# A change to a kernel

A Trainium2 kernel in raw Bass. Each change is traced through the code before it is run; then its result is given, and at the end why.

## The inputs

From the reference program:

~~~python
kernel_name = 'mk_gnn_preln_d2_gnn_r8_53ac95'
~~~

The reference program's inputs, by name, type and shape:

~~~text
x: float32 [6250, 256]
src: int32 [206250]
dst: int32 [206250]
edge_attr_64: float32 [206250, 64]
L0_gnn_W1: float32 [320, 512]
L0_gnn_b1: float32 [512]
L0_gnn_W2: float32 [512, 256]
L0_gnn_b2: float32 [256]
L1_gnn_w_neigh: float32 [256, 256]
L1_gnn_w_self: float32 [256, 256]
L1_gnn_b_self: float32 [256]
~~~

## The kernel

This version passes the check below. Parts that the changes do not touch are left out, as marked.

~~~python
from contextlib import ExitStack
import numpy as np
import concourse.bass as bass
from concourse import mybir
from concourse.alu_op_type import AluOpType as ALU
ACT = mybir.ActivationFunctionType
AX = mybir.AxisListType
F32 = mybir.dt.float32
F16 = mybir.dt.float16
BF16 = mybir.dt.bfloat16
I32 = mybir.dt.int32
U32 = mybir.dt.uint32
P = 128
def gnn_kernel(nc, x, src, dst, edges, w1, b1, w2, b2, wneighT, wselfT, bself, out):
    N, D = x.shape
# ... lines 16 to 19 left out
    CH = 8
    GE = CH * P
    G = -(-E // GE)
# ... lines 23 to 26 left out
    T = 2 * (-(-N // (2 * P)))
    NP = T * P
    TF = N // P
    REST = N - TF * P
    TN = TF + 1
    U = T // 2
    WIN = 48
    NW = -(-N // WIN)
    SLOTS = 6
    PARTS = 3
    FULL = G // SLOTS
    TAIL = G - FULL * SLOTS
    LAG = PARTS - 1
    H0 = 2, 2 + U
    XL = 8
    XPARTS = TF // XL
    SPAN = 4
    READY = 15
    AHEAD = 2
    EVEN = 64
    BODIES = (FULL - H0[0]) // SPAN
    REMAIN = G - (H0[0] + BODIES * SPAN) * SLOTS
    BESIDE = BODIES
    NEED = -(-4 * P // (SPAN * SLOTS))
    LIMIT = NEED, 4 * P - NEED * (SLOTS * H0[0] + READY - LAG)
    NM = 2 * P
    SL = P
    CB = NP // 2 // P
    CT = P // 2
    KEYS = 2 * TN
    SC = 8
    ST = CT // SC
    BC = SC // 2
    KB = 5
# ... lines 61 to 67 stand in the diff
    GC = 9
    GR = 2 * (P // GW) * GC
    WS = P // GW
# ... lines 71 to 84 stand in the diff
        order.append(t - 1)
        order += [DT + g for g in range(GT) if finish[g] == t]
    place = {t: m for m, t in enumerate(order)}
    KEY0 = U // 2 - NK
    NOKEY = 1024.0
    SCALE = 2048.0
# ... lines 91 to 97 stand in the diff
        def sb(name, shape, dt):
            return ctx.enter_context(nc.sbuf_tensor(name, shape, dt))
        def sem(name):
            return ctx.enter_context(nc.semaphore(name))
        def sems(name, n=2):
            return [sem(f"{name}{q}") for q in range(n)]
        table = nc.dram_tensor("h1_table", (NP, 2 * D), F16).ap()
        xr = sb("xr", [P, T, D], F32)
        hreg = sb("hreg", [P, T, D], F32)
        h0T = hreg[:, :, :].rearrange("p t (h n) -> p t h n", h=DH)
        htab = hreg[:, :, :].rearrange("p t d -> p (t d)").bitcast(F16).rearrange("p (t d) -> p t d", t=T)
        sumT = hreg[:, :, :].rearrange("p t d -> p (t d)").rearrange("p (h n) -> p h n", h=DH)
        areg = sb("areg", [P, NP], F32)
        acc = areg
        unreached = areg[:, P * TN:P * T]
        adj = areg[:, :].bitcast(BF16)[:, 0:2 * P * TN].rearrange("p (q n h) -> p q n h", q=2, n=P)
        rs1 = sb("rs1", [P, T], F32)
        nm1 = sb("nm1", [P, T], F32)
        cntN = sb("cntN", [P, T], F32)
        invT = sb("invT", [P, T], F32)
        wide = sb("wide", [P, 5 * HID + 2 * GB * SL + max(G * CH, RING * WS * D - 5 * HID - 2 * GB * SL, 2 * KB * SL)], F32)
        relT = wide[:, 5 * HID + 2 * GB * SL:5 * HID + 2 * GB * SL + G * CH].rearrange("p (g c) -> p g c", c=CH)
        base = sb("base", [1, G], I32)
        flag = sb("flag", [1, 2], I32)
        kreg = sb("kreg", [P, 2, DB, SL], I32)
        pairs16 = kreg[:, :, :, :].rearrange("p k b s -> p (k b s)").bitcast(F16).rearrange(
            "p (k j d) -> p k j d", k=2, d=2)
        w1a = wide[:, 0:HID]
        w1b = wide[:, HID:3 * HID].rearrange("p (h n) -> p h n", h=DH)
        w2s = wide[:, 3 * HID:5 * HID].rearrange("p (h n) -> p h n", h=HB)
        gidx = wide[:, 5 * HID:5 * HID + 2 * GB * SL].bitcast(I32).rearrange("p (k b s) -> p k b s", k=2, b=GB)
        gidxf = wide[:, 5 * HID:5 * HID + 2 * GB * SL].rearrange("p (k b s) -> p k b s", k=2, b=GB)
        near = wide[:, 0:RING * WS * D].bitcast(F16).rearrange("p (r w d) -> p r w d", r=RING, d=2 * D)
        wns = sb("wns", [P, DH, D], F32)
        wss = sb("wss", [P, DH, D], F32)
        b1T = sb("b1T", [P, HB], F32)
        b2bc = sb("b2bc", [P, D], F32)
        bsbc = sb("bsbc", [P, D], F32)
        ident = sb("ident", [P, P], F32)
        ident16 = sb("ident16", [P, P], F16)
        ones = sb("ones", [P, P], F32)
        iota = sb("iota", [P, WIN], F32)
# ... lines 140 to 145 stand in the diff
        gchunki = sb("gchunki", [GR, 1], I32)
        gnode0 = sb("gnode0", [GR, GB], F32)
        gstart = sb("gstart", [GR, GB], U32)
        gshift = sb("gshift", [GR, GB], F32)
        oreg = sb("oreg", [P, 2, BW], F32)
        more = sb("more", [P, 2, BW], F16)
        hbuf = sb("hbuf", [P, 2, 2, D], F32)
        hids = sb("hids", [P, 2, HB, NM], F32)
        deg = sb("deg", [FE, NM], F32)
        h0buf = sb("h0buf", [P, 2, D], F32)
        aggn = sb("aggn", [P, 2, NM], F32)
        st6 = sb("st6", [P, 2, 2, 6], F32)
        mv = sb("mv", [P, 2, 2, 2], F32)
        ve = sb("ve", [P, 2, 2], F32)
        sd = sb("sd", [P, 2, 2], F32)
        rsq = sb("rsq", [P, 2, 2], F32)
        nmq = sb("nmq", [P, 2, 2], F32)
        epst = sb("epst", [P, 1], F32)
        ln0 = sb("ln0", [P, 6, T], F32)
        viol = sb("viol", [P, 11], F32)
        limit = sb("limit", [P, 2], F32)
        noplace = sb("noplace", [P, NK + 1], F32)
        wstart = sb("wstart", [P, 1], F32)
        relw = sb("relw", [P, CH], F32)
        tot = sb("tot", [T, 1], F32)
        totb = sb("totb", [T, CB], F32)
        startu = sb("startu", [P, DB], U32)
        key, away = oreg[:, 0, 0:KB * SL], oreg[:, 1, 0:KB * SL]
        wspace = wide[:, 5 * HID + 2 * GB * SL:]
        khi = wspace[:, 0:KB * SL].bitcast(I32)
        key16 = [wspace[:, KB * SL:2 * KB * SL].bitcast(F16)[:, 0:KB * SL], more[:, 0, 0:KB * SL]]
        lo16 = [wspace[:, KB * SL:2 * KB * SL].bitcast(F16)[:, KB * SL:2 * KB * SL], more[:, 1, 0:KB * SL]]
# ... lines 178 to 180 left out
        onekey = [h[:, SC * P:SC * (P + KEYS)].rearrange("p (c k) -> p c k", c=SC) for h in h16]
# ... lines 182 to 187 left out
        onenear = neigh16[:, 0:RING * WS * GW].rearrange("p (r w n) -> p r w n", r=RING, n=GW)
        nearkey = neigh16[:, BW:BW + GB * GR]
        nearsrc = aggn[:, :, :].rearrange("p q n -> p (q n)").bitcast(U32)[:, 0:GB * GR]
# ... lines 191 to 196 left out
        ones_top = ones[:, :].bitcast(BF16).rearrange("p (n d) -> p n d", d=2)[:, 0:FE, 1]
# ... lines 198 to 213 left out
        bank = [cpl[0][:, 0, :], cpl[0][:, 1, :], cpl[1][:, 0, :], cpl[1][:, 1, :]]
# ... lines 215 to 245 left out
        s_startp = sem("s_startp")
# ... lines 247 to 271 left out
        s_dense = sem("s_dense")
# ... lines 273 to 285 left out
        s_out = sems("s_out_", 3)
# ... lines 287 to 321 left out
        def nodes_of(part):
            return part * XL, (part + 1) * XL if part < XPARTS - 1 else T
# ... lines 324 to 343 left out
        def mask_repeated(pool, v):
            return pool.affine_select(out=v, in_=v, compare_op=ALU.is_ge, fill=-NOKEY * 8, base=-REPEATED,
                                      pattern=[[1, CH]] + [[0, 2]] * (len(v.shape) - 2), channel_multiplier=CH)
# ... lines 347 to 352 left out
        def _(sp):
# ... lines 354 to 389 left out
                        load_slots((SPAN - 1) * (part - AHEAD) + i + 1)
                    load_x(part)
                loop(sp, load_slots, (SPAN - 1) * (XPARTS - AHEAD) + 1, FULL)
                for q in range(TAIL - 1):
                    load(FULL, q)
                load(FULL, TAIL - 1, last_edge_rows)
            with sp.Else():
                for part in range(AHEAD, XPARTS):
                    load_x(part)
                def load_any(g, rows_of=None):
                    sp.wait_ge(a_group, g)
                    sp.dma_start(edg[:, 0, :, :].rearrange("p c f -> p (c f)"),
                                 edge_rows(g) if rows_of is None else rows_of).then_inc(a_edges, 16)
                loop(sp, load_any, 1, GF)
                load_any(GF, last_edge_rows)
            def store_h1(i, q):
                u = 2 * i + q
                sp.wait_ge(s_tab[q], i + 1)
                sp.dma_start(table[bass.ds(2 * u * P, 2 * P), :].rearrange("(t p) d -> p t d", p=P),
                             htab[:, bass.ds(2 * u, 2), :]).then_inc(n_table, 16)
            def store_two(i):
                store_h1(i, 0)
                store_h1(i, 1)
            loop(sp, store_two, 0, U // 2)
            store_h1(U // 2, 0)
            with sp.If(in_places(sp)):
                def result(t, m, q, n=P):
                    sp.wait_ge(s_res, m + 1)
# ... lines 418 to 424 stand in the diff
                sp.wait_ge(s_adj, ST)
                load_index_table(sp, raw1i[:, 0], n_raw, dst)
                load_index_table(sp, raw1i[:, 1], n_raw, src)
                def any_result(t, n=P):
                    sp.wait_ge(n_res, t + 1)
                    sp.dma_start(out[bass.ds(t * P, n), :], hbuf[0:n, 0, 0, :]).then_inc(n_out, 16)
                loop(sp, any_result, 0, TF)
                any_result(TF, REST)
                sp.wait_ge(n_out, 16 * TN)
        @block.gpsimd
        def _(pool):
            pool.memset(xr[:, TF:T, :], 0.0).then_inc(s_zero, 1)
            pool.memset(viol[:, :], 0.0)
            pool.memset(epst[:, :], EPS)
            pool.memset(ident[:, :], 0.0)
# ... lines 440 to 445 stand in the diff
                      allow_small_or_imprecise_dtypes=True)
            pool.iota(limit[:, :], pattern=[[LIMIT[0] * P, 2]], base=LIMIT[1], channel_multiplier=LIMIT[0],
                      allow_small_or_imprecise_dtypes=True)
            pool.iota(node0[:, :], pattern=[[2 * P, DB]], base=0, channel_multiplier=2,
# ... lines 450 to 456 stand in the diff
                               base=0, pattern=[[-1, P]], channel_multiplier=1)
            pool.drain()
            pool.tensor_copy(ident16[:, :], ident[:, :])
            for k in range(2):
                pool.affine_select(out=below[:, k, :], in_=below[:, k, :], compare_op=ALU.is_ge, fill=1.0,
                                   base=k * P, pattern=[[-2, P]], channel_multiplier=1)
                pool.affine_select(out=below_windows[:, k, :].rearrange("p (t c w) -> p t c w", t=2, c=GC),
# ... lines 464 to 469 stand in the diff
            pool.wait_ge(s_idx_act, CH)
            mask_repeated(pool, relP[:, GF, :, :]).then_inc(s_masked, 1)
            def add_b2(u):
                pool.wait_ge(s_h0, 2 * u + 2)
                v = xr[:, bass.ds(2 * u, 2), :]
                pool.tensor_tensor(v, v, b2bc[:, :].unsqueeze(1).broadcast_to([P, 2, D]), ALU.add).then_inc(s_b2, 1)
            with pool.If(in_windows(pool)):
                pool.wait_ge(s_w, 9 * 16)
                loop(pool, add_b2, 0, U)
            with pool.Else():
                pool.wait_ge(a_trc, CH)
                mask_repeated(pool, dstT0[:, GF, :]).then_inc(s_masked, 1)
                pool.wait_ge(s_w, 9 * 16)
                loop(pool, add_b2, 0, U)
            pool.wait_ge(s_start, 1)
            for b in range(DB):
                for k, v in enumerate((dst, src)):
                    pool.indirect_dma_start(kreg[:, k, b, :], None, v.rearrange("(e a) -> e a", a=1),
                                            bass.IndirectOffsetOnAxis(ap=startu[:, b:b + 1], axis=0)).then_inc(s_places, 16)
                if b % KB in PAUSES:
                    pool.wait_ge(s_places, 16 * 2 * (b + 1))
            for b in range(GB):
                for k, v in enumerate((dst, src)):
                    pool.indirect_dma_start(gidx[0:GR, k, b, :], None, v.rearrange("(e a) -> e a", a=1),
                                            bass.IndirectOffsetOnAxis(ap=gstart[:, b:b + 1], axis=0)).then_inc(s_near, 16)
            with pool.If(in_places(pool)):
                pool.wait_ge(n_table, 16 * U)
                pool.wait_ge(s_nearsrc, 1)
                for k in range(GT * GC * WS):
                    n, w = k // WS, k % WS
                    if w == 0 and n >= RING:
                        pool.wait_ge(s_burst, n - RING + 1)
                    pool.wait_ge(s_cplp, ST + 1 + fetch_step[k])
# ... lines 503 to 505 left out
            with pool.Else():
                pool.wait_ge(n_trc, 2 * CH)
                mask_repeated(pool, dstT1[:, GF, :]).then_inc(s_masked, 2)
                def any_group(n):
                    pool.wait_ge(n_table, 16 * U)
# ... lines 511 to 516 left out
        def _(act):
# ... lines 518 to 580 left out
            with act.If(in_windows(act)):
                def span(k):
                    begun, due = k >= 1, k >= 2
                    us = [u for u in range(SPAN * k, SPAN * (k + 1)) if u < U]
# ... lines 585 to 618 left out
            with act.Else():
# ... lines 620 to 630 left out
                loop(act, both_h0, 1, U)
# ... lines 632 to 643 left out
            def copy_keys(n):
                act.wait_ge(s_keytr, n + 1)
                act.activation(pairs16[:, 0, bass.ds(n * KB * P, KB * P), :],
                               bank16[:, 0:KB * P].unsqueeze(2).broadcast_to([P, KB * P, 2]), ACT.Copy).then_inc(s_keyT, 1)
            def copy_places(n):
                act.wait_ge(s_lotr, n + 1)
                act.activation(pairs16[:, 1, bass.ds(n * KB * P, KB * P), :],
                               bank16[:, 0:KB * P].unsqueeze(2).broadcast_to([P, KB * P, 2]), ACT.Copy).then_inc(s_loT, 1)
# ... lines 652 to 671 left out
            for n in range(NK - 1):
                layer0(KEY0 + n, n)
            hidden(U // 2 - 1, 0, own=1)
            hidden(U // 2 - 1, 1, own=1)
            copy_keys(NK - 1)
            for q in range(2):
                sd_of(U // 2 - 1, q)
            copy_places(NK - 1)
            hidden(U // 2, 0, own=2)
            hidden(U // 2, 1, own=2)
            def copy_counts(t, par, s):
                act.wait_ge(s_cplp, t * ST + s + 1)
                step = adj[:, par, :, :].rearrange("p n h -> p (n h)")[:, s * SC * KEYS:(s + 1) * SC * KEYS]
                act.activation(step.rearrange("p (a k) -> p a k", a=2),
                               cpl[s % 2][:, :, 0:BC * KEYS], ACT.Copy).then_inc(s_adj, 1)
# ... lines 687 to 696 left out
            for s in range(ST):
                if s < 2:
                    h1(U // 2 - 1, s)
                if s == 4:
                    sd_of(U // 2, 0)
                    h1(U // 2, 0)
                copy_counts(0, 0, s)
            act.wait_ge(s_tab[0], U // 2 + 1)
            act.wait_ge(s_tab[1], U // 2)
            with act.If(in_places(act)):
                for t in range(DT):
                    if t < DT - 1 and t > 0:
                        act.wait_ge(s_dense, t)
                    ends = [g for g in range(GT) if finish[g] == t]
                    for s in range(ST):
                        if t < DT - 1:
                            copy_counts(t + 1, (t + 1) % 2, s)
                        if t > 0 and s == 1:
                            h1_tile(t - 1, place[t - 1])
                        if t > 0 and s == 3:
                            copy_transposed(place[t - 1])
                        for g in ends:
                            if s == 4:
                                h1_tile(DT + g, place[DT + g])
                            if s == 5:
                                copy_transposed(place[DT + g])
                h1_tile(DT - 1, place[DT - 1])
                copy_transposed(place[DT - 1])
            with act.Else():
# ... lines 726 to 739 left out
                loop(act, self_part, 1, TN)
# ... lines 741 to 753 left out
                loop(act, copy_sums, 1, TN)
        @block.tensor
        def _(pe):
# ... lines 757 to 832 left out
            def complete_counts():
                pe.wait_ge(s_h0T, U)
# ... lines 835 to 886 left out
            with pe.Else():
# ... lines 888 to 894 left out
                loop(pe, h0tr, 1, U)
# ... lines 896 to 899 left out
                        else:
                            pe.wait_ge(s_edges[0], 16)
                        pe.wait_ge(a_oneh, g * NW + w + 1)
                        edge_sums(bank[0], 0).then_inc(a_sum, 1)
                any_group(0)
                loop(pe, any_group, 1, G)
                pe.wait_ge(s_w, 9 * 16)
                def any_layer0(i):
                    for part, *which in parts.values():
                        part(i, *which)
                any_layer0(0)
                loop(pe, any_layer0, 1, BESIDE)
                complete_counts()
            def part_hidden(k, b):
                for q in range(2):
                    hidden(BESIDE, k, b, q)
            part_hidden(0, 0)
            part_hidden(0, 1)
            pe.wait_ge(s_acc, 1)
            counts_by_node(4 * (BESIDE + 1), T).then_inc(s_cntp, 1)
            part_hidden(1, 0)
            pe.wait_ge(s_cnt, 1)
            pe.transpose(bank[1][0:T, 0:P], cntN[:, :], ident[:, :]).then_inc(s_cntT, 1)
            for k in range(2):
                pe.matmul(bank[0][:, 0:CB], below[:, k, :], cntN[:, :].rearrange("p (b k) -> p k b", k=2)[:, k, :],
                          start=(k == 0), stop=False)
            part_hidden(1, 1)
            pe.wait_ge(s_totb, 1)
# ... lines 928 to 935 stand in the diff
                    pe.wait_ge(s_keyT, n + 1)
                elif later(n):
                    pe.wait_ge(s_loT, n)
                for j in range(KB):
                    ins = pe.transpose(bank16[:, j * P:(j + 1) * P], v[:, j * SL:(j + 1) * SL], ident16[:, :])
                ins.then_inc(done, 1)
            def inverses(i):
                if i == BESIDE + 1:
                    pe.wait_ge(s_inv, 1)
                    pe.wait_ge(s_start, 1)
                else:
                    pe.wait_ge(s_agg[0], i)
                    pe.wait_ge(s_agg[1], i)
                for k in range(min(4, T - 4 * i)):
                    ins = pe.transpose(bank[0][:, k * P:(k + 1) * P], invT[:, 4 * i + k:4 * i + k + 1].broadcast_to([P, P]),
                                       ident[:, :])
                ins.then_inc(s_invp, 1)
            def layer0(i, n=None):
                all_hidden(i)
                inverses(i + 1)
                all_outer(i, 0)
                if n is not None:
                    key_transposes(n, key16[n % 2], s_keytr)
                all_outer(i, 1)
                if n is not None:
                    key_transposes(n, lo16[n % 2], s_lotr)
            inverses(BESIDE + 1)
            for q in range(2):
# ... lines 964 to 966 left out
            for n in range(NK):
                layer0(KEY0 + n, n)
            def near_transposes():
                pe.wait_ge(s_x1[1], U // 2)
                pe.wait_ge(s_hids[0], 2 * (U // 2) + 2)
                pe.wait_ge(s_nearin, 1)
                for k, o in enumerate((bank[7], bank[5])):
                    for b in range(GB):
                        ins = pe.transpose(o[:, b * GR:(b + 1) * GR], gidxf[0:GR, k, b, :], ident[0:GR, 0:GR])
                ins.then_inc(s_neartr, 1)
            def count_noplace():
                pe.wait_ge(s_x1[0], U // 2 + 1)
                pe.wait_ge(s_nopl, 1)
                pe.matmul(bank[6][0:1, 0:NK + 1], ones[:, 0:1], noplace[:, :], start=True, stop=True).then_inc(s_noplp, 1)
            def couples(t, s):
                n = t * ST + s
                pe.wait_ge(s_one, n + 1)
                if isinstance(n, int) and n < 2:
                    pe.wait_ge(s_loT, NK)
# ... lines 986 to 988 left out
                for c in range(SC):
                    ins = pe.matmul(cpl[q][:, c // BC, (c % BC) * KEYS:(c % BC + 1) * KEYS], onesrc[q][:, c, :],
                                    onekey[q][:, c, :], start=True, stop=True)
                ins.then_inc(s_cplp, 1)
            def dense(t, par, h0_, h1_):
                for h in range(h0_, h1_):
                    ins = pe.matmul(bank[4 + par], adj[:, par, :, h], htab[:, h, :], start=(h == 0), stop=(h == TN - 1))
# ... lines 996 to 1012 left out
            def near_sums(n):
                c, r = n % GC, n % RING
                if c == 0 and n > 0:
                    pe.wait_ge(s_res, place[DT + n // GC - 1] + 1)
                pe.wait_ge(s_rows[r], 16 * WS * (n // RING + 1))
                pe.wait_ge(s_onenear, n + 1)
                for w in range(WS):
                    ins = pe.matmul(bank[7][w * GW:(w + 1) * GW, :], onenear[:, r, w, :], near[:, r, w, :],
                                    start=(c == 0), stop=(c == GC - 1))
                ins.then_inc(s_burst, 1)
            all_hidden(U // 2, own=2)
            for s in range(ST):
                couples(0, s)
                if s == 1:
                    all_outer(U // 2, 0)
# ... lines 1028 to 1030 left out
            with pe.If(in_places(pe)):
                cut = [TN * s // ST for s in range(ST + 1)]
                for t in range(DT):
                    par = t % 2
                    pe.wait_ge(s_adj, t * ST + ST)
                    if t < 2:
                        pe.wait_ge(s_nearsrc, 1)
                    else:
                        pe.wait_ge(s_res, place[t - 2] + 1)
                    ends = [g for g in range(GT) if finish[g] == t]
                    for s in range(ST):
                        if t < DT - 1:
                            couples(t + 1, s)
                        if t == 0 and s == 5:
                            pe.wait_ge(s_tab[1], U // 2)
                            pe.wait_ge(s_tab[0], U // 2 + 1)
                        ins = dense(t, par, cut[s], cut[s + 1])
                        if s == ST - 1:
                            ins.then_inc(s_dense, 1)
                        if t > 0 and s == 2:
                            transposes(place[t - 1])
                        if t > 0 and s == 4:
                            products(place[t - 1], bank[5 - par])
                        for g in ends:
                            if s == 5:
                                transposes(place[DT + g])
                            if s == 6:
                                products(place[DT + g], bank[7])
                        for n, at in enumerate(quad_step):
                            if at == t * ST + s:
                                near_sums(n)
                transposes(place[DT - 1])
                products(place[DT - 1], bank[4 + (DT - 1) % 2])
            with pe.Else():
                pe.wait_ge(s_adj, ST)
# ... lines 1066 to 1087 left out
                loop(pe, self_part, 1, TN)
# ... lines 1089 to 1110 left out
                loop(pe, neigh, 1, TN)
        @block.vector
        def _(dve):
# ... lines 1114 to 1128 left out
            dve.tensor_scalar(viol[:, 6:7], viol[:, 2:3], viol[:, 4:5], -1.0, ALU.min, ALU.mult)
# ... lines 1130 to 1135 left out
            dve.tensor_copy(base[0:1, :], bank[6][0:1, 0:G]).then_inc(s_base, 1)
# ... lines 1137 to 1140 left out
            def layernorm0(part):
# ... lines 1142 to 1145 left out
                dve.tensor_tensor(ln0[:, 5, lo:hi], ln0[:, 4, lo:hi], ln0[:, 1, lo:hi], ALU.mult).then_inc(s_ln0, 1)
            def add_window(into, start, part):
                v = into[..., bass.ds(start, WIN)]
                return dve.tensor_tensor(v, v, part, ALU.add)
            def in_window(o, rel):
                return dve.tensor_tensor(o, iota[:, :].unsqueeze(1).broadcast_to([P, CH, WIN]),
# ... lines 1152 to 1157 left out
            def mean_edges(i, q):
# ... lines 1159 to 1161 left out
                dve.tensor_tensor(aggn[q * FE:(q + 1) * FE, q, :], acc[0:FE, bass.ds((2 * i + q) * NM, NM)], deg[:, :],
                                  ALU.mult).then_inc(s_agg[q], 1)
            def add_x(i, q):
# ... lines 1165 to 1167 left out
                dve.tensor_tensor(v, v, bank[6 + q][:, :].rearrange("p (t d) -> p t d", t=2), ALU.add).then_inc(s_x1[q], 1)
# ... lines 1169 to 1173 left out
            def variance(i, q):
# ... lines 1175 to 1178 left out
                dve.tensor_scalar(ve[:, q, :], mv[:, q, :, 1], EPS, None, ALU.add).then_inc(s_var1[q], 1)
# ... lines 1180 to 1183 left out
            def ln1(i, q):
# ... lines 1185 to 1187 left out
                dve.tensor_scalar(rsq[:, q, :], sd[:, q, :], SCALE, None, ALU.mult)
                dve.scalar_tensor_tensor(nmq[:, q, :], mv[:, q, :, 0], -SCALE, sd[:, q, :], ALU.mult,
                                         ALU.mult).then_inc(s_ln1[q], 1)
# ... lines 1191 to 1200 left out
            def keys(n):
                frm = kreg[:, 1, bass.ds(n * KB, KB), :].rearrange("p b s -> p (b s)")
                dve.wait_ge(s_places, 16 * 2 * KB * (n + 1))
# ... lines 1204 to 1206 left out
                dve.tensor_tensor(key.rearrange("p (b s) -> p b s", b=KB), kreg[:, 0, bass.ds(n * KB, KB), :],
                                  node0[:, bass.ds(n * KB, KB)].unsqueeze(2).broadcast_to([P, KB, SL]), ALU.subtract)
                dve.tensor_scalar(khi, frm, 7, None, ALU.arith_shift_right)
                dve.drain()
                dve.scalar_tensor_tensor(away, key, -1.0, key, ALU.add, ALU.mult)
                dve.scalar_tensor_tensor(lo16[n % 2], khi, -float(P), frm, ALU.mult, ALU.add)
                dve.scalar_tensor_tensor(key, key, float(TN), khi, ALU.mult, ALU.add)
                dve.drain()
                dve.tensor_scalar(away, away, 0.5, NOKEY, ALU.is_gt, ALU.mult)
                dve.drain()
                dve.tensor_reduce(noplace[:, bass.ds(n, 1)], away, AX.X, ALU.add)
                dve.scalar_tensor_tensor(key16[n % 2], key, NOKEY, away, ALU.min, ALU.max).then_inc(s_keys, 1)
            def mean_by(i, q):
                dve.wait_ge(s_invp, i - BESIDE)
                dve.wait_ge(s_hidp[q], 2 * i)
                dve.tensor_tensor(aggn[q * FE:(q + 1) * FE, q, :], acc[0:FE, (2 * i + q) * NM:(2 * i + q + 1) * NM],
                                  bank[0][0:FE, q * NM:(q + 1) * NM], ALU.mult).then_inc(s_agg[q], 1)
# ... lines 1224 to 1240 left out
            with dve.If(in_windows(dve)):
                def prepare(i, q):
                    in_window(oneh[:, q % PARTS, :, :], tile_pairs(relP, SLOTS * i + q)[:, :, 0]).then_inc(s_oneh[q], 1)
                def start_of(i, q):
                    return dve.value_load(base[0:1, bass.ds(SLOTS * i + q, 1)], min_val=0, max_val=N - 1)
                def add(i, q, start=None):
# ... lines 1247 to 1259 left out
                def step(i, q, between=()):
# ... lines 1261 to 1265 left out
                    if due:
                        add(*due, start)
# ... lines 1268 to 1275 left out
                def span(k, size=SPAN * SLOTS):
                    for j in range(SPAN * SLOTS):
                        between = [(part, k - back, *which) for at, back, part, *which in parts if at == j and k >= back]
                        if j == 6 and k + 1 < XPARTS:
                            between.append((layernorm0, k + 1))
# ... lines 1281 to 1288 left out
                for q in range(TAIL - LAG, TAIL):
                    add(FULL, q)
                dve.drain()
                dve.nop().then_inc(s_acc, 1)
            with dve.Else():
                dve.wait_ge(s_base, 1)
                for part in range(XPARTS):
                    layernorm0(part)
                dve.wait_ge(s_masked, 2)
                def any_group(g):
                    dve.memset(wstart[:, :], 0.0)
                    dve.drain()
                    with dve.Fori(0, NW) as w:
                        dve.tensor_scalar(relw[:, :], tile_of(dstT0, g), wstart[:, 0:1], None, ALU.subtract)
                        dve.drain()
                        dve.tensor_scalar(wstart[:, :], wstart[:, :], float(WIN), None, ALU.add)
                        in_window(oneh[:, 0, :, :], relw[:, :]).then_inc(a_oneh, 1)
                        dve.wait_ge(a_sum, g * NW + w + 1)
                        add_window(acc[:, :], w * WIN, bank[0][:, 0:WIN])
                        dve.drain()
                    dve.nop().then_inc(a_group, 1)
                any_group(0)
                loop(dve, any_group, 1, G)
                all_means(0, 0)
                all_means(0, 1)
                layer0(0)
                loop(dve, layer0, 1, BESIDE - 1)
                all_means(BESIDE, 0)
                all_means(BESIDE, 1)
                x1_stats(BESIDE - 1, 0)
                dve.drain()
                dve.nop().then_inc(s_acc, 1)
            dve.wait_ge(s_cntp, 1)
            dve.tensor_copy(cntN[:, :], bank[3][:, 0:T]).then_inc(s_cnt, 1)
            dve.wait_ge(s_cntT, 1)
# ... lines 1324 to 1329 stand in the diff
            dve.drain()
            dve.tensor_copy(gchunk[:, 0:1], gchunki[:, :])
            dve.drain()
            dve.tensor_scalar(gchunk[:, 1:2], gchunk[:, 0:1], float(GC), None, ALU.is_ge)
            dve.drain()
            dve.scalar_tensor_tensor(gchunk[:, 2:3], gchunk[:, 1:2], -float(GC), gchunk[:, 0:1], ALU.mult, ALU.add)
            dve.scalar_tensor_tensor(gchunk[:, 3:4], gchunk[:, 1:2], -1.0, gchunk[:, 0:1], ALU.mult, ALU.add)
            dve.drain()
            dve.tensor_scalar(gchunk[:, 2:3], gchunk[:, 2:3], float(SL), None, ALU.mult)
            dve.tensor_scalar(gchunk[:, 3:4], gchunk[:, 3:4], -float(P), None, ALU.mult)
            dve.tensor_scalar(gchunk[:, 4:5], gchunk[:, 1:2], 0.0, None, ALU.mult)
            dve.drain()
            dve.tensor_scalar(gnode0[:, :], gnode0[:, :], gchunk[:, 3:4], None, ALU.add)
            dve.wait_ge(s_startp, 1)
            dve.tensor_scalar(gstart[:, :], bank[1][0:GR, 0:GB], gchunk[:, 2:3], float(E - SL), ALU.add, ALU.min)
            dve.tensor_scalar(gshift[:, :], bank[1][0:GR, 0:GB], gchunk[:, 2:3], float(E - SL), ALU.add, ALU.subtract)
            dve.tensor_scalar(startu[:, :], bank[0][:, 0:DB], float(E - SL), None, ALU.min).then_inc(s_start, 1)
            ln1(BESIDE - 1, 0)
            x1_stats(BESIDE - 1, 1)
            low_part(BESIDE - 1, 0)
            ln1(BESIDE - 1, 1)
            low_part(BESIDE - 1, 1)
            for n in range(NK):
                layer0(BESIDE + n, n, means=mean_by)
            def twice(n, k):
                return pairs16[:, k, bass.ds(n * SC, SC), :]
            def one_hots(t, s):
                n = t * ST + s
                q = s % 2
                if not isinstance(n, int) or n >= 2:
                    dve.wait_ge(s_cplp, n - 1)
                for o, k, size in ((onesrc, 1, P), (onekey, 0, KEYS)):
                    ins = dve.tensor_tensor(o[q].rearrange("p c (v d) -> p c v d", d=2),
                                            iota16[:, 0:size].rearrange("p (v d) -> p v d", d=2).unsqueeze(1)
                                            .broadcast_to([P, SC, size // 2, 2]),
                                            twice(n, k).unsqueeze(2).broadcast_to([P, SC, size // 2, 2]), ALU.is_equal)
                ins.then_inc(s_one, 1)
            def near_in():
                dve.wait_ge(s_near, 16 * 2 * GB)
                late = [spare[0:GR, b * SL:(b + 1) * SL] for b in range(GB - 1)] + [unreached[0:GR, 0:SL]]
                dve.drain()
                for b in range(GB):
                    dve.tensor_scalar(late[b], iota16[0:GR, :], gshift[:, b:b + 1], -NOKEY * 8, ALU.is_lt, ALU.mult)
                dve.tensor_copy(gidxf[0:GR, 1, :, :], gidx[0:GR, 1, :, :])
                dve.drain()
                for b in range(GB):
                    ins = dve.scalar_tensor_tensor(gidxf[0:GR, 0, b, :], gidx[0:GR, 0, b, :], gnode0[:, b:b + 1],
                                                   late[b], ALU.subtract, ALU.add)
                ins.then_inc(s_nearin, 1)
            def near_out():
                dve.wait_ge(s_neartr, 1)
                dve.tensor_copy(nearkey, bank[7][:, 0:GB * GR])
                dve.tensor_scalar(nearsrc, bank[5][:, 0:GB * GR], 0.0, None, ALU.max).then_inc(s_nearsrc, 1)
                dve.drain()
                out_of = spare[:, 0:GB * GR]
                dve.scalar_tensor_tensor(out_of, nearkey, 1.0 - GW, nearkey, ALU.add, ALU.mult)
                dve.drain()
# ... lines 1387 to 1392 stand in the diff
            mean_by(last, 0)
            dve.wait_ge(s_loT, 1)
            dve.wait_ge(s_keys, NK)
            one_hots(0, 0)
            x1_stats(last - 1, 0)
            x1_stats(last - 1, 1)
            ln1(last - 1, 0)
            ln1(last - 1, 1)
            one_hots(0, 1)
            near_in()
            one_hots(0, 2)
            low_part(last - 1, 0)
            one_hots(0, 3)
            x1_stats(last, 0)
            ln1(last, 0)
            one_hots(0, 4)
            low_part(last - 1, 1)
            near_out()
            for s in range(5, ST):
                one_hots(0, s)
            low_part(last, 0)
            dve.wait_ge(s_loT, NK)
            dve.wait_ge(s_noplp, 1)
            dve.tensor_reduce(viol[0:1, 1:2], bank[6][0:1, 0:NK + 1], AX.X, ALU.add)
            dve.drain()
            dve.tensor_scalar(flag[0:1, 1:2], viol[0:1, 1:2], NOKEY * (P * (DB * SL + GB * GR) - E), 1.0, ALU.not_equal,
                              ALU.mult).then_inc(s_flag1, 1)
            with dve.If(in_places(dve)):
                def sum_parts(t, m, done, count, frm):
                    dve.wait_ge(done, count)
                    if later(m):
                        dve.wait_ge(s_trp, m)
                    inv = invT[:, bass.ds(t, 1)]
                    dve.tensor_scalar(sumN[:, :], frm[:, 0:D], inv, None, ALU.mult)
                    dve.drain()
                    dve.scalar_tensor_tensor(sumN[:, :], frm[:, D:2 * D], inv, sumN[:, :], ALU.mult,
                                             ALU.add).then_inc(s_sumN, 1)
                def result(t, m, q, stored, frm):
                    dve.wait_ge(s_outq, m + 1)
                    if stored is not None:
                        dve.wait_ge(s_out[q], 16 * stored)
                    dve.scalar_tensor_tensor(finished[q], frm[:, 0:D], 1.0 / SCALE, bsbc[:, :], ALU.mult, ALU.add)
                    dve.drain()
                    dve.tensor_tensor(finished[q], finished[q], tile_of(xr, t), ALU.add).then_inc(s_res, 1)
                def one_near(n):
                    if n >= RING:
                        dve.wait_ge(s_burst, n - RING + 1)
                    dve.tensor_tensor(onenear[:, n % RING, :, :], iota16[:, 0:GW].unsqueeze(1).broadcast_to([P, WS, GW]),
                                      nearkey[:, n * WS:(n + 1) * WS].unsqueeze(2).broadcast_to([P, WS, GW]),
                                      ALU.is_equal).then_inc(s_onenear, 1)
                for t in range(DT):
                    par = t % 2
                    ended = [g for g in range(GT) if finish[g] == t - 1]
                    ends = [g for g in range(GT) if finish[g] == t]
                    for s in range(ST):
                        if t < DT - 1:
                            one_hots(t + 1, s)
                        if t > 0 and s == 1:
                            sum_parts(t - 1, place[t - 1], s_dense, t, bank[5 - par])
                        for g in ends:
                            if s == 3:
                                sum_parts(DT + g, place[DT + g], s_burst, GC * (g + 1), bank[7])
                        for g in ended:
                            if s == 0:
                                result(DT + g, place[DT + g], 2, g or None, bank[7])
                        if t > 0 and s == 7:
                            result(t - 1, place[t - 1], 1 - par, (t - 1) // 2 or None, bank[5 - par])
# ... lines 1460 to 1467 stand in the diff
                dve.memset(sumT, 0.0)
                dve.wait_ge(n_raw, 8 * 16)
                for k in range(2):
                    for b, m in ((0, G0), (1, G1)):
                        dve.tensor_copy(raw1[0:m, k, b, :], raw1i[0:m, k, b, :])
                dve.drain()
                dve.nop().then_inc(n_rawf, 1)
                def self_add(t):
                    dve.wait_ge(n_selfp, t + 1)
                    v = tile_of(xr, t)
                    dve.scalar_tensor_tensor(v, bank[5][:, 0:D], 1.0 / SCALE, v, ALU.mult, ALU.add).then_inc(n_self, 1)
                    dve.drain()
                    dve.tensor_tensor(v, v, bsbc[:, :], ALU.add)
                loop(dve, self_add, 0, TN)
                dve.wait_ge(s_masked, 3)
                with dve.Fori(0, G) as g:
                    dve.memset(wstart[:, :], 0.0)
                    dve.drain()
                    with dve.Fori(0, NW) as w:
                        dve.tensor_scalar(relw[:, :], tile_of(dstT1, g), wstart[:, 0:1], None, ALU.subtract)
                        dve.drain()
                        dve.tensor_scalar(wstart[:, :], wstart[:, :], float(WIN), None, ALU.add)
                        in_window(oneb, relw[:, :]).then_inc(n_oneb, 1)
                        dve.wait_ge(n_sum, g * NW + w + 1)
                        add_window(sumT, w * WIN, bank[0][:, 0:DH * WIN].rearrange("p (h w) -> p h w", h=DH))
                        dve.drain()
                    dve.nop().then_inc(n_group, 1)
                dve.drain()
                dve.nop().then_inc(n_done, 1)
                def any_result(t):
# ... lines 1498 to 1500 left out
                    dve.scalar_tensor_tensor(hbuf[:, 0, 0, :], bank[6][:, 0:D], invT[:, bass.ds(t, 1)], tile_of(xr, t),
                                             ALU.mult, ALU.add).then_inc(n_res, 1)
                any_result(0)
                loop(dve, any_result, 1, TN)
# ... lines 1505 to 1507 left out
def kernel(**inputs):
# ... lines 1509 to 1514 left out
    for name in _INS:
        a = _np.asarray(inputs[name])
        a = _np.ascontiguousarray(a.T if name in _TRANSPOSED else a)
        arrays[f"in_{name}_dram"] = a
        args.append(nc.dram_tensor(f"in_{name}_dram", a.shape, _mybir.dt.from_np(a.dtype), kind="ExternalInput").ap())
# ... lines 1520 to 1524 left out
~~~

## The check

Each version is built for the chip and then run in the instruction-level simulator with its race detector on. The run must end, and the outputs must be finite and agree with the reference within bounds. A version can fail by a data race, a semaphore race, a deadlock, NaN or inf, wrong values, a read of memory that it has not written, or a refusal by the build. The simulator fills memory that was never written with NaN and refuses most reads of bytes that still belong to an earlier tile.

## Change 1, to the kernel above

~~~diff
--- before.py
+++ after.py
@@ -61,7 +61,7 @@
     PAUSES = 2, 4
     GB = 5
     DB = CB - GB
-    DT = 2 * DB
+    DT = 2 * DB - 1
     GT = TN - DT
     NK = DB // KB
     GW = 32
@@ -71,14 +71,14 @@
     RING = 5
     BW = 7 * SL
     STEPS = DT * ST
-    PACE = 11
+    PACE = 5, 4
     LANDED = 3
-    fetch_step = [k * 10 // PACE for k in range(GT * GC * WS)]
+    fetch_step = [k * PACE[1] // PACE[0] for k in range(GT * GC * WS)]
     quad_step, finish = [], []
     for g in range(GT):
         free = (finish[-1] + 1) * ST + 3 if finish else 0
         for c in range(GC):
-            quad_step.append(max(fetch_step[(g * GC + c + 1) * WS - 1] + LANDED, free))
+            quad_step.append(max([fetch_step[(g * GC + c + 1) * WS - 1] + LANDED, free] + [n + 1 for n in quad_step[-1:]]))
         finish.append(quad_step[-1] // ST + 1)
     order = []
     for t in range(1, DT + 1):
@@ -91,7 +91,7 @@
     EPS = 1e-5
     assert 0 < TAIL < SLOTS and G1 < P and FULL > H0[1] and U % SPAN == 1 and U % 2 == 1
     assert TF % XL == 0 and XPARTS * SPAN == U - 1 and XL == 2 * SPAN and XPARTS == BODIES - 1 and FE == 64 and NP >= N + WIN
-    assert finish[-1] < DT - 1 and len(order) == TN and max(fetch_step) < STEPS - ST and T == TN + 1 and DB % KB == 0 and CB == U and BC * KEYS <= 512
+    assert finish[-1] < DT - 1 and len(order) == TN and DT + 2 * GB == TN and max(fetch_step) < STEPS - ST and T == TN + 1 and DB % KB == 0 and CB == U and BC * KEYS <= 512
     assert KEY0 == BESIDE + 1 and PAUSES[-1] == KB - 1 and E < 2 ** 24 and GR <= P and GB * GR <= 512
     ctx = ExitStack()
     with ctx:
@@ -140,6 +140,8 @@
         iota16 = sb("iota16", [P, P], F16)
         below = sb("below", [P, 2, P], F32)
         tiles_before = sb("tiles_before", [T, CB], F32)
+        tiles_near = sb("tiles_near", [T, GB], F32)
+        totn = sb("totn", [T, GB], F32)
         below_windows = sb("below_windows", [P, 2, GR], F32)
         node0 = sb("node0", [P, DB], F32)
         gchunk = sb("gchunk", [GR, 5], F32)
@@ -418,7 +420,7 @@
                     sp.dma_start(out[t * P:t * P + n, :], finished[q][0:n, :]).then_inc(s_out[q], 16)
                 for m, t in enumerate(order):
                     result(t, m, t % 2 if t < DT else 2, REST if t == TN - 1 else P)
-                sp.wait_ge(s_out[0], 16 * (DT // 2))
+                sp.wait_ge(s_out[0], 16 * -(-DT // 2))
                 sp.wait_ge(s_out[1], 16 * (DT // 2))
                 sp.wait_ge(s_out[2], 16 * GT)
             with sp.Else():
@@ -440,6 +442,7 @@
             pool.memset(ones[:, :], 1.0)
             pool.memset(below[:, :, :], 0.0)
             pool.memset(tiles_before[:, :], 0.0)
+            pool.memset(tiles_near[:, :], 0.0)
             pool.iota(iota[:, :], pattern=[[1, WIN]], base=0, channel_multiplier=0,
                       allow_small_or_imprecise_dtypes=True)
             pool.iota(iota16[:, :], pattern=[[1, P]], base=0, channel_multiplier=0,
@@ -450,7 +453,7 @@
                       allow_small_or_imprecise_dtypes=True)
             pool.memset(below_windows[:, :, :], 0.0)
             pool.iota(gchunki[:, :], pattern=[[0, 1]], base=0, channel_multiplier=1)
-            pool.iota(gnode0[:, :], pattern=[[2 * P, GB]], base=2 * P * DB, channel_multiplier=GW,
+            pool.iota(gnode0[:, :], pattern=[[2 * P, GB]], base=P * DT, channel_multiplier=GW,
                       allow_small_or_imprecise_dtypes=True)
             pool.drain()
             pool.affine_select(out=ident[:, :], in_=ident[:, :], compare_op=ALU.not_equal, fill=1.0,
@@ -464,6 +467,8 @@
                                    in_=below_windows[:, k, :].rearrange("p (t c w) -> p t c w", t=2, c=GC),
                                    compare_op=ALU.is_ge, fill=1.0, base=k * P, pattern=[[-P, 2], [0, GC], [-GW, P // GW]],
                                    channel_multiplier=1)
+            pool.affine_select(out=tiles_near[:, :], in_=tiles_near[:, :], compare_op=ALU.is_ge, fill=1.0,
+                               base=-DT, pattern=[[-2, GB]], channel_multiplier=1)
             pool.affine_select(out=tiles_before[:, :], in_=tiles_before[:, :], compare_op=ALU.is_ge, fill=1.0,
                                base=0, pattern=[[-2, CB]], channel_multiplier=1).then_inc(s_const, 1)
             pool.memset(acc[:, :], 0.0).then_inc(s_const, 1)
@@ -928,8 +933,8 @@
             pe.matmul(bank[0][:, 0:CB], ones[0:T, :], totb[:, :], start=False, stop=True)
             for k in range(2):
                 pe.matmul(bank[1][0:GR, 0:GB], below_windows[:, k, :],
-                          cntN[:, :].rearrange("p (b k) -> p k b", k=2)[:, k, DB:CB], start=(k == 0), stop=False)
-            pe.matmul(bank[1][0:GR, 0:GB], ones[0:T, 0:GR], totb[:, DB:CB], start=False, stop=True).then_inc(s_startp, 1)
+                          cntN[:, DT:TN].rearrange("p (b k) -> p k b", k=2)[:, k, :], start=(k == 0), stop=False)
+            pe.matmul(bank[1][0:GR, 0:GB], ones[0:T, 0:GR], totn[:, :], start=False, stop=True).then_inc(s_startp, 1)
             def key_transposes(n, v, done):
                 pe.wait_ge(s_keys, n + 1)
                 if done is s_lotr:
@@ -1324,6 +1329,7 @@
             dve.tensor_reduce(tot[:, :], bank[1][0:T, 0:P], AX.X, ALU.add)
             dve.tensor_scalar(invT[:, :], cntN[:, :], 1.0, None, ALU.max)
             dve.drain()
+            dve.tensor_scalar(totn[:, :], tiles_near[:, :], tot[:, 0:1], None, ALU.mult)
             dve.tensor_scalar(totb[:, :], tiles_before[:, :], tot[:, 0:1], None, ALU.mult).then_inc(s_totb, 1)
             dve.reciprocal(invT[:, :], invT[:, :]).then_inc(s_inv, 1)
             dve.tensor_scalar(gchunki[:, :], gchunki[:, :], 2, None, ALU.arith_shift_right)
@@ -1387,6 +1393,9 @@
                 dve.tensor_scalar(out_of, out_of, 0.5, NOKEY, ALU.is_gt, ALU.mult)
                 dve.drain()
                 dve.tensor_reduce(noplace[:, NK:NK + 1], out_of, AX.X, ALU.add)
+                dve.drain()
+                dve.scalar_tensor_tensor(noplace[:, NK:NK + 1], cntN[:, DT:DT + 1], NOKEY, noplace[:, NK:NK + 1], ALU.mult,
+                                         ALU.add)
                 dve.drain()
                 dve.nop().then_inc(s_nopl, 1)
             last = U // 2
@@ -1460,8 +1469,9 @@
                         for n, at in enumerate(quad_step):
                             if at - 2 == t * ST + s:
                                 one_near(n)
-                sum_parts(DT - 1, place[DT - 1], s_dense, DT, bank[5])
-                result(DT - 1, place[DT - 1], 1, DT // 2 - 1, bank[5])
+                par = (DT - 1) % 2
+                sum_parts(DT - 1, place[DT - 1], s_dense, DT, bank[4 + par])
+                result(DT - 1, place[DT - 1], par, (DT - 1) // 2, bank[4 + par])
             with dve.Else():
                 dve.wait_ge(n_table, 16 * U)
                 dve.tensor_scalar(invT[:, :], invT[:, :], 1.0 / SCALE, None, ALU.mult)
~~~

### Trace

1. Hunks in order.
 - Constants: `DT = 2 * DB - 1`, so `GT` grows. `PACE` becomes a pair, and `quad_step` gets a strict-increase term.
 - Assert: `DT + 2 * GB == TN` is added.
 - SBUF: `tiles_near` and `totn`, [T, GB] fp32.
 - SP: the final wait on `s_out[0]`.
 - Pool: memset and `affine_select` of `tiles_near`; base of `gnode0`.
 - PE: the `bank[1]` group takes `cntN[:, DT:TN]` and `totn`.
 - DVE: writes `totn`; adds a term to `noplace[:, NK]`; the last `sum_parts`/`result` use `par`.

2. Sizes. The printed N = 6250 gives U = 25, and `T == TN + 1`, `U % 4 == 1`, `CB == U`, `DB % 5 == 0` and `BC * KEYS <= 512` (4·2·TN) agree with it. Then T = 50, TN = 49, DB = 20, NK = 4, KEY0 = 8, GR = 72, ST = 8. Old DT = 40, GT = 9. New DT = 39, GT = 10, and 39 + 10 = 49 meets the new assert. GB·GR = 360 ≤ 512.

3. Schedule. There are 10·9·4 = 360 fetches and `fetch_step[359]` = 1436//5 = 287. STEPS − ST = 312 − 8 = 304, so that assert holds.
 - g=0 quads: 5, 8, 11, 15, 18, 21, 24, 27, 31; finish 4; free 43.
 - g=1: 43, 44, 45, 46, 47, 50, 53, 56, 59; finish 8; free 75.
 - g=2 ends at 88, finish 12. g=3 ends at 117, finish 15. g=4 ends at 146, finish 19. g=5 ends at 175, finish 22. g=6 ends at 203, finish 26. g=7 ends at 232, finish 30. g=8 ends at 261, finish 33.
 - g=9: free 275, ends at 287+3 = 290, finish 37.
 `finish[-1] < DT - 1` is 37 < 38. Each finish lies in 1..39, so `order` has 39 + 10 = 49 entries.

4. Can the ring of five deadlock? DVE issues `one_near(n)` at quad_step[n] − 2 and waits `s_burst` ≥ n − 4, given by `near_sums(n-5)`. Strict increase puts that at quad_step[n] − 5 or earlier, three steps behind DVE, and its one-hots and `onenear` are already issued. On Pool, fetch k waits `s_cplp` ≥ 9 + fetch_step[k]; PE's `couples(t + 1, s)` reaches that at step fetch_step[k], and `near_sums` comes three or more steps later. The largest need is 296; `s_cplp` reaches 39·8 = 312. Each of these waits for a quad is met at a step earlier than the quad's own.

5. Order of `s_res`. A group with finish f gets its result at t = f+1, s = 0, after tile f−1 (t = f, s = 7) and before tile f (t = f+1, s = 7). `order` gives f−1, DT+g, f. For g=9 that is t = 38, s = 0, still inside the loop. The next group's first quad is at (f+1)·8+3 or later and waits `s_res, place[...] + 1`, so `bank[7]` is free. For g=0, `near_sums(0)` is at step 5, after the t=0 wait on `s_nearsrc`, which follows DVE's copy out of `bank[7]`.

6. Odd DT and parity. Dense tile 38 goes to `bank[4 + 0]`. PE ends with `products(place[38], bank[4 + (DT - 1) % 2])` = bank[4]. DVE now has par = 0, `frm` bank[4], done `s_dense` ≥ 39, `finished[0]`, stored (DT−1)//2 = 19. Even tiles before 38 number 19, so the wait of 16·19 is exact. SP uses t%2 = 0 for tile 38. Its final waits are `16 * -(-DT // 2)` = 320 for 20 even tiles, 16·19 for odd ones and 16·10 for near ones. All match the stores.

7. `tiles_near`. The affine value is −39 + t − 2b; where negative, 1 is filled, so column b marks tiles below 39 + 2b. Its memset is before `pool.drain()` and the select after it, so no core reads another's unfinished bytes. The select precedes the `tiles_before` select that increments `s_const`; that is the position in which `below_windows` is already written. DVE's wait on `s_const` is in left-out lines; `totb` needs the later select, so any wait enough for `totb` covers this one.

8. `totn` is written after the drain behind `tot`, and just before `totb`, which increments `s_totb`. Does `s_totb` cover it? The Trainium skill's PSUM page calls VectorE's queue strict FIFO, and the increment is on the later engine instruction, whose completion is behind `totn`'s in that pipe. PE reads it after `pe.wait_ge(s_totb, 1)`. The form matches `one_hots`, where one increment covers two outputs.

9. PE group. `cntN[:, DT:TN]` has 10 columns; `(b k) -> k b` yields [P, 5] with stride 2, a legal fp32 moving operand. `below_windows[:, k]` is [128, 72], the output [72, 5]. `totn` is [50, 5] against `ones[0:50, 0:72]`. The sum is edges in tiles below 39+2b, plus those of the pair before 128t + 32w. Start is on the first matmul only. `bank[1]`'s old contents were reduced into `tot` before `s_totb`.

10. `gnode0`. Row p = 4(9t+c)+w begins as 4992 + 256b + 32p. `gchunk[3]` is −128(8t+c), leaving 4992 + 256b + 128t + 32w. That is the first node of the window whose start step 9 computes. Group g = 2b+t is tile 39+g = `DT + g`, consistent with the column order k = (g·9+c)·4+w over `nearsrc` and `nearkey`. All 360 columns are written by the five transposes from rows 0..71 gathered by `gidx[0:GR]`, so columns 324..359, newly used, are not stale. The last window ends at node 6271, the end of tile 48.

11. Does tile 39 get summed twice? Dense pair 19 covers tiles 38 and 39, but loops stop at t = 38 (`couples(t + 1)` for t < 38), whose columns are 64t..64t+63. Tile 39 is output only as g = 0. No double sum.

12. Flag count. Tile 39's edges are now placed in dense and near slots alike, so unplaced slots fall by c39. The new instruction adds `cntN[:, 39] * NOKEY`, and the ones matmul sums it over partitions, restoring 1024·(slots − E). Values are multiples of 1024 with quotient below 373760, exact in fp32. The read of `noplace[:, NK]` is behind the new drain; `cntN` is complete and has its own buffer. `s_nopl` follows another drain.

13. Capacity. Tile 39 moves from 128 slots per two nodes to 1152 per 32 nodes. FULL is 30..33, so about 32 edges per node, roughly 1024 per window. That fits unless the draw is unlucky, and then `flag` selects the general branch, which does not depend on DT in its printed lines.

14. Space grows by 40 bytes per partition before padding; the total cannot be formed. `copy_transposed`, `transposes` and `products` are partly left out, but are called with place and bank arguments that steps 5 and 6 show consistent.

15. Weighing. No fault was found. The riskiest new access is PE's read of `totn`, closed by `pe.wait_ge(s_totb, 1)` behind the later `totb` write; next is the last tile's bank, closed by `bank[4 + par]` with par = 0. What remains is the hidden lines and SBUF space. The forecast is a pass.

Verdict before the run: it passes the check (chance of passing: 90 in 100).

### Result

The version passed the check. It also gave the right result on a Trainium2 chip.

## Why change 1 passed

A near version deadlocked:

~~~text
DeadlockException: Deadlock detected!
simulate(): machine quiescent with 19 timeline(s) still parked — deadlock:
  core 0 I-10269: parked on SemWait { wait: SyncWait { sync_type: semaphore, id: 187, ant_name: Some("s_one"), wait_mode: sem_ge_imm, wait_value: Some(115), wait_reg: None }, receive_overhead_ns: 12 }
  core 0 I-1342: parked on SemWait { wait: SyncWait { sync_type: semaphore, id: 203, ant_name: Some("s_burst"), wait_mode: sem_ge_imm, wait_value: Some(28), wait_reg: None }, receive_overhead_ns: 8 }
[cut]
~~~

From that version to this one:

~~~diff
--- before.py
+++ after.py
@@ -79,5 +79,5 @@
         free = (finish[-1] + 1) * ST + 3 if finish else 0
         for c in range(GC):
-            quad_step.append(max(fetch_step[(g * GC + c + 1) * WS - 1] + LANDED, free))
+            quad_step.append(max([fetch_step[(g * GC + c + 1) * WS - 1] + LANDED, free] + [n + 1 for n in quad_step[-1:]]))
         finish.append(quad_step[-1] // ST + 1)
     order = []
~~~

The tightest place is the five-deep ring of near quads (`RING = 5`). `one_near(n)` runs on DVE at `quad_step[n] - 2` and waits for `s_burst` ≥ n − 4. That needs `near_sums(n-5)`, which PE issues only at its own quad step.

The near version lacked `[n + 1 for n in quad_step[-1:]]`, so quads whose own step is not past `free` collapse onto `free`. For g=3, `free` is 13·8+3 = 107, and n=27..32 give 91, 95, 98, 101, 104 and 107 before the max. All six land on step 107. At step 105 DVE issues all six `one_near` calls. The sixth, n=32, waits `s_burst` ≥ 28, which is `near_sums(27)` at step 107. PE stops before that, at step 106 (t=13, s=2), where `couples(14, 2)` waits `s_one` ≥ 115. DVE gives that only after `one_near(32)`. The two printed values, 115 and 28, are exactly these. Which engine owns each instruction is likely, since the message names none. Pool's fetch for n=32 also waits for 28.

The passing line spreads them to 107..112. `one_near(32)` comes at 110, after `near_sums(27)` at 107. In general `near_sums(n-5)` is at `quad_step[n] - 5` or earlier. The deciding rule, a wait that only a later step can meet, comes from the code and the message. The changed last tile agrees too: bank 4, `finished[0]`, 19 earlier stores.

The trace in hindsight. The forecast was right. Step 4 decided it: it tested the ring of five and closed it with the strict increase, putting `near_sums(n-5)` ahead of `one_near(n)`. It did not work out that without the term six g=3 quads share step 107. The finish list (4, 8, 12, 15, 19, 22, 26, 30, 33, 37), the largest wait 296 and the 19 earlier even tiles recount correctly.
Step 7 leaned on a DVE wait in left-out lines, step 14 on partly hidden helpers and an unformed space total. Step 13 estimated the draw. The result settles the build's space and correct output for the tested inputs. It does not show which branch `flag` selected.

To carry over. When a schedule computed at build time feeds a ring of R slots, count how many entries a `max(..., free)` can put on one step. More than R deadlocks if the producer issues them ahead of work that the consumer's engine needs before it frees the first slot.
